# A change to a kernel

A Trainium2 kernel in raw Bass. Each change is traced through the code before it is run; then its result is given, and at the end why.

## The inputs

The reference program's inputs, by name, type and shape:

~~~text
x: float32 [2, 2048, 512]
ctx_1024: float32 [2, 154, 512]
mask_Bx1xSxS2_ik1: int32 [2, 1, 2048, 154]
L0_attn_w_qkv: float32 [1536, 512]
L0_attn_b_qkv: float32 [1536]
L0_attn_w_o: float32 [512, 512]
L0_attn_b_o: float32 [512]
L0_xattn_W_q: float32 [512, 512]
L0_xattn_b_q: float32 [512]
L0_xattn_W_k: float32 [512, 512]
L0_xattn_b_k: float32 [512]
L0_xattn_W_v: float32 [512, 512]
L0_xattn_b_v: float32 [512]
L0_xattn_W_o: float32 [512, 512]
L0_xattn_b_o: float32 [512]
L0_ffn_W_r: float32 [512, 512]
L0_ffn_W_k: float32 [512, 512]
L0_ffn_W_v: float32 [512, 512]
L0_ffn_mu_r: float32 [512]
L0_ffn_mu_k: float32 [512]
~~~

## The kernel

This version passes the check below. Parts that the changes do not touch are left out, as marked.

~~~python
import numpy as np
import concourse.bass as bass
from concourse import mybir
from concourse.alu_op_type import AluOpType as ALU
F32 = mybir.dt.float32
F32R = mybir.dt.float32r
I32 = mybir.dt.int32
ACT = mybir.ActivationFunctionType
P = 128
B, S, D = 2, 2048, 512
KT = D // P
CTX = 154
HEADS, DK = 16, D // 16
HPG = P // DK
HG = HEADS // HPG
GK = HPG * CTX
SELF_DH = 64
GT = 256
TPG = GT // P
NG = B * S // GT
GPB = NG // B
RING = 4
# ... lines 23 to 29 left out
LATE_WEIGHTS = ("cross_wo", "ffn_wk", "ffn_wr", "ffn_wv")
ROWS = ("self_bk", "self_bv_row", "self_bo", "cross_bv", "cross_bo")
class Flag:
    def __init__(self, nc, ctx, name, per=1, step=1):
        self.sem, self.per, self.step = ctx.enter_context(nc.semaphore(name)), per, step
        self.up = (self.sem, step)
    def at(self, n, k=None):
        return self.sem, (n * self.per + (self.per if k is None else k)) * self.step
class Map:
    def __init__(self, nc):
        self.nc, self.at, self.end = nc, -(-nc.sbuf_base // 32) * 32, nc.sbuf_usable_end
        self.spots = {}
    def place(self, name, shape, dtype=F32):
# ... lines 43 to 48 left out
    def pair(self, name, shape):
        return self.place(name + "_hi", shape, F32R), self.place(name + "_lo", shape, F32R)
# ... lines 51 to 54 left out
    def raw_pair(self, name, shape):
        hi = self.place(name + "_hi", shape, F32R)
        raw = self.shared(name + "_raw", shape)
        return raw, hi, self.place(name + "_lo", shape, F32R)
# ... lines 59 to 64 left out
def lower_blocks():
    return [(i, j) for i in range(KT) for j in range(i) if j * P < min(i * P, D - 2 * P)]
# ... lines 67 to 70 left out
def prologue(nc, io, mem, banks, weights, kv, m_in, xt, x_ring, place, fold_in):
    from contextlib import ExitStack
    kt, v_first, v_rest, c_row = kv[:4]
    ident, ones, col_sb = io["ident"], io["ones"], io["col_sb"]
    m_hi, m_lo = m_in[1:]
    xt_in, xt_hi, xt_lo = xt
    x_in, x_hi, x_lo = zip(*x_ring)
    ctx_t, w_k, w_v, bv_row, v_raw, x_sum = (place[x] for x in ("ctx_t", "cross_wk", "cross_wv", "bv_row", "v_raw", "x_sum"))
    f = place["fold"]
    g, t, kv_t, s_part, c_part = f["g"], f["t"], f["kv_t"], f["s_part"], f["c_part"]
    u0 = f["u"][0]
    lower = lower_blocks()
    gram = [banks[0:4], banks[4:8]]
    bk = col_sb[:, 3 * KT:4 * KT]
    rows_of = [(r, min(P, B * CTX - r)) for r in range(0, B * CTX, P)]
    TILES = B * S // P
    HALF = TILES // B
    wide = lambda name: io[name].rearrange("(k p) n -> p k n", p=P)
# ... lines 89 to 95 stand in the diff
        while row < b * CTX + P:
            n, to = min(b * CTX + P - row, P - row % P), row - b * CTX
            placements.append((v_first[to:to + n, b, :], v_raw[row % P:row % P + n, row // P, :]))
            row += n
    for j in range(HPG):
        for b in range(B):
            row = b * CTX + P
            while row < (b + 1) * CTX:
                n, to = min((b + 1) * CTX - row, P - row % P), j * DK + row - b * CTX - P
                placements.append((
# ... lines 106 to 108 left out
    with ExitStack() as ctx:
        flag = lambda name, per=1, step=1: Flag(nc, ctx, name, per, step)
        ctx_in, wv_in, wk_in, bv_in, cols_in = (
            flag(x, 1, 16) for x in ("ctx_in", "cross_wv_in", "cross_wk_in", "cross_bv_in", "cols_in"))
        x_here = [flag(f"gram_x{i}", 1, 16) for i in range(RING)]
# ... lines 114 to 117 left out
        placed = flag("kv_placed", len(placements), 16)
# ... lines 119 to 121 left out
        g_dve, g_act, g_whole = flag("g_dve", KT // 2), flag("g_act", KT // 2), flag("g_whole", len(lower))
        s_mm, s_ok, mirror_mm = flag("s_mm"), flag("s_ok"), flag("mirror_mm")
        t_mm, t_ok, s_part_ok, c_part_ok = flag("t_mm", KT), flag("t_ok", KT), flag("s_part", 1 + KT), flag("c_part", KT)
        kv_mm, kv_ok, u_mm, u_ok = flag("kv_mm"), flag("kv_ok", 2 * KT), flag("u_mm", KT), flag("u_ok", KT)
        c_mm, c_ok = flag("c_mm"), flag("c_ok")
        m_mm, m_out, m_eye, m_high, m_low = (flag(x, KT) for x in ("m_mm", "m_out", "m_eye", "m_high", "m_low"))
        def sp_program(sp):
            def load(j):
                if j >= RING:
                    sp.wait_ge(*split_lo.at(j - RING))
                    sp.wait_ge(*summed.at(j - RING))
                sp.dma_start(x_in[j % RING][:], io["x_rows"][j * P:(j + 1) * P, :]).then_inc(*x_here[j % RING].up)
            for j in range(RING):
                load(j)
            sp.dma_start(ctx_t[:], wide("ctx_cols")).then_inc(*ctx_in.up)
            sp.dma_start(w_v[:], wide("cross_wv")).then_inc(*wv_in.up)
            sp.dma_start(w_k[:], wide("cross_wk")).then_inc(*wk_in.up)
            sp.dma_start(bv_row[:], io["rows"][3:4, :].broadcast_to([P, D])).then_inc(*bv_in.up)
            sp.dma_start(col_sb[:], io["cols"]).then_inc(*cols_in.up)
            for j in range(RING, 5 * RING):
# ... lines 142 to 151 stand in the diff
            sp.dma_start(xt_in[:], wide("x_cols")[:, :, 0:GT]).then_inc(*xt_here.up)
            sp.wait_ge(*placed.at(0))
        def act_program(act):
            def high(*tiles):
                for j in tiles:
                    act.wait_ge(*x_here[j % RING].at(j // RING))
                    if j >= RING:
                        act.wait_ge(*gram_mm.at(j - RING))
                    act.activation(x_hi[j % RING][:], x_in[j % RING][:], ACT.Copy).then_inc(*split_hi.up)
            def weight_high(i):
                raw, hi, _ = weights[early[i]]
                act.wait_ge(*w_here[early[i]].at(0))
                act.activation(hi[:], raw[:], ACT.Copy).then_inc(*w_high.up)
            def take_sums(b):
                act.wait_ge(*gram_mm.at((b + 1) * HALF - 1))
                for i in range(1, KT, 2):
                    c0 = min(i * P, D - 2 * P)
                    act.activation(g[b][:, i, c0:D], gram[b][i][:, c0:D], ACT.Copy).then_inc(*g_act.up)
            high(0, 1, 2, 3, 4, 5, 6, 7)
            for name in early:
                act.dma_start(weights[name][0][:], wide(name)).then_inc(*w_here[name].up)
            for name in ("self_wv", "self_wk", "self_wo", "self_wq"):
                act.dma_start(f[name][:], wide(name)).then_inc(*fold_in.up)
            for r, name in enumerate(("self_bk", "self_bv", "self_bo")):
                act.dma_start(f[name][:], io["rows"][r:r + 1, :].broadcast_to([P, D])).then_inc(*fold_in.up)
# ... lines 177 to 187 left out
            for q in range(KT):
                act.wait_ge(*u_mm.at(0, q + 1))
                act.activation(u0[:, q, :], u_bank[q][:], ACT.Copy).then_inc(*u_ok.up)
# ... lines 191 to 193 left out
            for i in range(KT):
                act.wait_ge(*m_mm.at(0, i + 1))
                act.activation(t[0][:, i, :], m_bank[i][:], ACT.Copy).then_inc(*m_out.up)
                act.wait_ge(*m_eye.at(0, i + 1))
                act.activation(m_hi[:, i, :], t[0][:, i, :], ACT.Copy).then_inc(*m_high.up)
        def dve_program(dve):
            def low(*tiles):
                for j in tiles:
                    dve.wait_ge(*split_hi.at(j))
                    if j >= RING:
                        dve.wait_ge(*gram_mm.at(j - RING))
                    i = j % RING
                    dve.tensor_tensor(x_lo[i][:], x_in[i][:], f32(x_hi[i][:]), ALU.subtract).then_inc(*split_lo.up)
            def weight_low(i):
                raw, hi, lo = weights[early[i]]
                dve.wait_ge(*w_high.at(i))
                dve.tensor_tensor(lo[:], raw[:], f32(hi[:]), ALU.subtract).then_inc(*w_low.up)
            def take_sums(b):
                dve.wait_ge(*gram_mm.at((b + 1) * HALF - 1))
                for i in range(0, KT, 2):
                    c0 = min(i * P, D - 2 * P)
                    dve.tensor_copy(g[b][:, i, c0:D], gram[b][i][:, c0:D]).then_inc(*g_dve.up)
            def take_mirror(b):
                dve.wait_ge(*s_mm.at(b))
                dve.tensor_copy(f["s_col"][:, b, :], s_bank[b][:, 0:KT]).then_inc(*s_ok.up)
                dve.wait_ge(*mirror_mm.at(b))
                for n, (i, j) in enumerate(lower):
                    dve.tensor_copy(g[b][:, i, j * P:(j + 1) * P],
                                    mirror_bank[b][n // KT][:, n % KT * P:(n % KT + 1) * P]).then_inc(*g_whole.up)
            def take_t(*parts):
                for i in parts:
                    dve.wait_ge(*t_mm.at(0, i + 1))
                    dve.scalar_tensor_tensor(t[0][:, i, :], f["self_bv"][:], f["s_col"][:, 0, i:i + 1], t_bank[i][:],
                                             ALU.mult, ALU.add).then_inc(*t_ok.up)
            low(0, 1, 2, 3, 4, 5, 6, 7)
            dve.wait_ge(*bv_in.at(0))
            for r, (r0, rn) in enumerate(rows_of):
                dve.wait_ge(*v_mm.at(0, r + 1))
                dve.tensor_tensor(v_raw[0:rn, r, :], gram[1][r][0:rn, :], bv_row[0:rn, :],
# ... lines 233 to 258 stand in the diff
            dve.wait_ge(*cols_in.at(0))
            for q in range(KT):
                dve.wait_ge(*u_ok.at(0, q + 1))
                if q == 0:
                    dve.tensor_scalar(c_part[:], u0[:, q, :], col_sb[:, q:q + 1], None, ALU.mult).then_inc(*c_part_ok.up)
                else:
                    dve.wait_ge(*c_part_ok.at(0, q))
                    dve.scalar_tensor_tensor(c_part[:], u0[:, q, :], col_sb[:, q:q + 1], c_part[:],
                                             ALU.mult, ALU.add).then_inc(*c_part_ok.up)
# ... lines 268 to 282 stand in the diff
            pool.wait_ge(*made.at(1))
            pool.affine_select(out=ident[:], in_=ident[:], compare_op=ALU.not_equal, fill=1.0, base=0,
                               pattern=[[-1, P]], channel_multiplier=1)
            def add(j):
                b = j // HALF
                pool.wait_ge(*x_here[j % RING].at(j // RING))
                if j:
                    pool.wait_ge(*summed.at(j - 1))
                pool.tensor_tensor(x_sum[:, b, :], x_sum[:, b, :], x_in[j % RING][:], ALU.add).then_inc(*summed.up)
            for j in range(RING):
                add(j)
            pool.memset(ones[:], 1.0).then_inc(*zeroed.up)
            pool.memset(v_rest[:], 0.0).then_inc(*zeroed.up)
            for j in range(RING, 2 * RING):
# ... lines 297 to 302 left out
            for j in range(2 * RING, TILES):
                add(j)
        def pe_program(pe):
            def sums(*tiles):
                for j in tiles:
                    b, i = j // HALF, j % RING
# ... lines 309 to 311 left out
                    for r in range(KT):
                        c0 = min(r * P, D - 2 * P)
                        cols = slice(r * P, (r + 1) * P)
                        m = three_pass(pe, gram[b][r][:, c0:D], (x_hi[i][:, cols], x_lo[i][:, cols]),
                                       (x_hi[i][:, c0:D], x_lo[i][:, c0:D]), first=j % HALF == 0, last=(j + 1) % HALF == 0)
                    m.then_inc(*gram_mm.up)
            def mirror(b):
# ... lines 319 to 321 left out
                for k in range(KT):
                    m = pe.matmul(s_bank[b][:, k:k + 1], x_sum[:, b, k * P:(k + 1) * P], ones[:, 0:1], start=True, stop=True)
                m.then_inc(*s_mm.up)
                for n, (i, j) in enumerate(lower):
                    m = pe.transpose(mirror_bank[b][n // KT][:, n % KT * P:(n % KT + 1) * P],
                                     g[b][:, j, i * P:(i + 1) * P], ident[:])
                m.then_inc(*mirror_mm.up)
            def t_product(*parts):
                for i in parts:
                    for k in range(KT):
# ... lines 332 to 337 stand in the diff
            for r, (r0, rn) in enumerate(rows_of):
                for k in range(KT):
                    m = pe.matmul(gram[1][r][0:rn, :], ctx_t[:, k, r0:r0 + rn], w_v[:, k, :],
                                  start=(k == 0), stop=(k == KT - 1))
                m.then_inc(*v_mm.up)
            pe.wait_ge(*wk_in.at(0))
            for m4 in range(KT):
# ... lines 345 to 354 left out
            pe.wait_ge(*g_whole.at(0))
            pe.wait_ge(*s_ok.at(0))
            pe.wait_ge(*fold_in.at(0))
# ... lines 358 to 363 left out
            for q in range(KT):
                cols = slice(q * P, (q + 1) * P)
                for k in range(KT):
                    pe.matmul(kv_bank[:, cols], t[0][:, k, cols], f["self_wk"][:, k, cols], start=(k == 0), stop=False)
                m = pe.matmul(kv_bank[:, cols], s_part[:, cols], f["self_bk"][:, cols], start=False, stop=True)
            m.then_inc(*kv_mm.up)
            sums(24, 25, 26, 27)
            pe.wait_ge(*kv_ok.at(0))
            for q in range(KT):
# ... lines 373 to 387 stand in the diff
            dve_program(nc.vector)
            pool_program(nc.gpsimd)
            pe_program(nc.tensor)
def main_tiles(mem):
    tile = {}
    for i in range(2):
        tile[f"x1_{i}"] = mem.place(f"x1_{i}", [P, TPG, D])
    tile["q"] = mem.place("q", [P, HG, GT])
    for i in range(2):
        tile[f"prob{i}"] = mem.place(f"prob{i}", [P, TPG, GK])
    for i in range(2):
        tile[f"rest{i}"] = mem.place(f"prob_rest{i}", [P, TPG, P])
    tile["prob_t"] = mem.place("prob_t", [P, HPG + 1, GT])
    tile["ot_hi"], tile["ot_lo"] = mem.pair("o_t", [P, HG, GT])
    for i in range(2):
        tile[f"x2_{i}"] = mem.place(f"x2_{i}", [P, TPG, D])
    tile["x2t"] = mem.place("x2_t", [P, KT, 1 + GT])
    tile["diff"] = mem.place("diff", [P, KT, GT])
    tile["gate"] = mem.place("gate_then_y", [P, TPG, D])
# ... lines 407 to 409 left out
    ka_hi = mem.place("k_act_hi", [P, KT, GT], F32R)
    square = mem.shared("square", [P, KT, GT])
    tile["k_act"] = relu, square, ka_hi, mem.place("k_act_lo", [P, KT, GT], F32R)
    return tile
def layers(nc, io, mem, tile, psum, weights, kv, m_in, xt, park, fold, out):
    from contextlib import ExitStack
    kt, v_first, v_rest, c_row, bo_row = kv
    col_sb = io["col_sb"]
    g1, t1, kv_t1, u1 = (fold[x][1] for x in ("g", "t", "kv_t", "u"))
    s_col, s_part, c_part = (fold[x] for x in ("s_col", "s_part", "c_part"))
    m_raw, m_hi, m_lo = m_in
    x_in, xt_hi, xt_lo = xt
    m_park, c_park = park
    w = {name: pair[1:] for name, pair in weights.items()}
    raw = {name: pair[0] for name, pair in weights.items()}
    ident, ones = io["ident"], io["ones"]
    x_cols = io["x_cols"].rearrange("(k p) n -> p k n", p=P)
    bq = col_sb[:, 2 * KT:3 * KT]
    s_bank, t_bank, rv_bank = psum[0:3]
    d0, d1 = (x[:] for x in psum[3:5])
# ... lines 430 to 433 left out
    halves = lambda bank: bank[:].rearrange("p (k n) -> p k n", k=2)
    by_k = lambda bank: bank[:].rearrange("p (k n) -> p k n", k=KT)
    with ExitStack() as ctx:
# ... lines 437 to 441 left out
        mask_in = mem.place("mask_in", [P, TPG, CTX], I32)
        mask_add = [mem.place(f"mask_add{i}", [P, TPG, CTX]) for i in range(2)]
        norm = {k: (mem.place(f"stats_{k}", [P, TPG, 6]), mem.place(f"moments_{k}", [P, TPG, 2]),
                    mem.place(f"var_{k}", [P, TPG]), mem.place(f"rstd_{k}", [P, TPG])) for k in (1, 2, 3)}
        neg_half = mem.place("neg_half", [P, TPG])
        minus_one = mem.place("minus_one", [P, HPG])
        row_min, row_sum, row_inv = (mem.place(x, [P, 2, TPG, HPG]) for x in ("row_min", "row_sum", "row_inv"))
        two = {"y": (d1, d0), "x1": (d1, d0), "q": (d0, d1), "o": (d1, d0), "x2": (d0, d1), "k": (d0, d1), "r": (d1, d0),
               "v": (d0, d1)}
        free = [s_bank[:, i, :] for i in range(HPG)]
        last = {("o", LAST): (d0, d1), ("x2", LAST - 1): (d1, d0), ("r", LAST - 2): (d0, d1), ("r", LAST - 1): free[0:2],
# ... lines 453 to 462 stand in the diff
        fu_mm, fu_ok, fc_mm, fc_ok = flag("fold_u_mm", KT), flag("fold_u_ok", KT), flag("fold_c_mm"), flag("fold_c_ok")
        fm_mm, fm_out, fm_eye = (flag(x, KT) for x in ("fold_m_mm", "fold_m_out", "fold_m_eye"))
        m_here, c_here = flag("m_here", 1, 16), flag("c_here", 1, 16)
        m_hi_ok, m_lo_ok = flag("m_hi"), flag("m_lo")
        x_here, x_hi_ok, x_lo_ok = flag("x_here", 1, 16), flag("x_hi_ok"), flag("x_lo_ok")
        y_mm, y_sum = flag("y_mm", TPG), flag("y_sum", TPG)
        ln_stat, ln_mom, ln_ok = ({k: flag(f"{x}{k}", TPG) for k in (1, 2, 3)} for x in ("stat", "mom", "ln"))
        ln_var, ln_rstd = ({k: flag(f"{x}{k}") for k in (1, 2, 3)} for x in ("var", "rstd"))
        tr1_mm, x1t_hi_ok, x1t_lo_ok, x1_bo = flag("tr1_mm", TPG), flag("x1t_hi", TPG), flag("x1t_lo", TPG), flag("x1_bo")
# ... lines 472 to 484 left out
        parts = ((0, slice(0, D), free[2]), (1, slice(0, D // 2), free[3]), (1, slice(D // 2, D), d0))
        end_mm, end_gated, end_sum, end_stat = (flag(x, len(parts)) for x in ("end_mm", "end_gated", "end_sum", "end_stat"))
        end_mom, end_var, end_rstd, end_ok = (flag(x, TPG) for x in ("end_mom", "end_var", "end_rstd", "end_ok"))
        end_kept = flag("end_kept", TPG, 16)
        def sp_program(sp):
            def load_mask(n):
                if n:
                    sp.wait_ge(*mask_ok.at(n - 1))
                sp.dma_start(mask_in[:], io["mask"][n * GT:(n + 1) * GT, :]
# ... lines 494 to 497 left out
            def load_batch(b):
# ... lines 499 to 502 left out
                sp.wait_ge(*y_sum.at(b * GPB - 1))
# ... lines 504 to 509 left out
            sp.dma_start(bo_row[:], io["rows"][4:5, :].broadcast_to([P, D])).then_inc(*bo_here.up)
            for n in range(-1, NG + 3):
                a, e = n + 1, n - 2
                if n == 1:
                    sp.wait_ge(*fc_ok.at(0))
                    sp.dma_start(c_park, fold["c_row"][:]).then_inc(*c_parked.up)
# ... lines 516 to 522 left out
                if n == 1:
                    sp.wait_ge(*fm_eye.at(0))
                    sp.dma_start(m_park.rearrange("p (k n) -> p k n", k=KT), t1[:]).then_inc(*m_parked.up)
                    sp.wait_ge(*fm_mm.at(0))
                    sp.dma_start(raw["ffn_wv"][:], io["ffn_wv"].rearrange("(k p) n -> p k n", p=P)).then_inc(*w_here.up)
# ... lines 528 to 534 left out
        def act_program(act):
# ... lines 536 to 538 left out
            def take_u(*parts):
                for k in parts:
                    act.wait_ge(*fu_mm.at(0, k + 1))
                    act.activation(u1[:, k, :], (d1, d0)[k % 2][:], ACT.Copy).then_inc(*fu_ok.up)
            def take_m(i):
                act.wait_ge(*fm_mm.at(0, i + 1))
                act.activation(t1[:, i, :], m_bank[i], ACT.Copy).then_inc(*fm_out.up)
# ... lines 546 to 548 left out
            def x1t_high(n, t):
                act.wait_ge(*tr1_mm.at(n, t + 1))
                act.activation(xt_hi[:, :, t * P:(t + 1) * P], by_k(bank("x1", n, t)), ACT.Copy).then_inc(*x1t_hi_ok.up)
            def take_q(n, h):
# ... lines 553 to 555 left out
                for i in range(2):
                    g = 2 * h + i
                    m = act.activation(q[:, g, :], bank("q", n, h)[:, i * GT:(i + 1) * GT], ACT.Identity, bias=bq[:, g:g + 1])
                m.then_inc(*q_out.up)
            def exponentials(n, g, t):
                buf = g % 2
                act.wait_ge(*s_min.at(n, g * TPG + t + 1))
                for h in range(HPG):
# ... lines 564 to 567 left out
            def take_turned(n, g, t):
# ... lines 569 to 571 left out
                act.activation(pt[:, 0:HPG, t * P:(t + 1) * P], t_bank[:].rearrange("p (c n) -> p c n", c=HPG),
                               ACT.Copy).then_inc(*t_out.up)
            def take_rest(n, g):
                act.wait_ge(*rest_mm.at(n, g + 1))
                act.activation(pt[:, HPG, :], rest_t, ACT.Copy).then_inc(*rest_out.up)
# ... lines 577 to 581 left out
            def k_relu_half(n, h):
# ... lines 583 to 586 left out
                elif h == 0:
                    act.wait_ge(*m_parked.at(0))
                act.activation(relu[:, kt2, :], halves(bank("k", n, h)), ACT.Relu).then_inc(*k_relu.up)
# ... lines 590 to 593 left out
            def r_gate(n, t):
# ... lines 595 to 597 left out
                act.activation(gate[:, t, :], bank("r", n, t)[:], ACT.Tanh, scale=0.5).then_inc(*r_out.up)
            def turned_x2(n, t):
                act.wait_ge(*tr2_mm.at(n, t + 1))
                act.wait_ge(*carried.at(n))
                act.activation(x2t[:, :, 1 + t * P:1 + (t + 1) * P], by_k(bank("x2", n, t)),
# ... lines 603 to 606 left out
            for n in range(-1, LAST):
# ... lines 608 to 620 left out
                if live(n):
# ... lines 622 to 635 left out
                    if n == 1:
                        take_m(2)
# ... lines 638 to 674 left out
                if n == 0:
                    take_m(0)
                if n == 1:
                    take_m(3)
# ... lines 679 to 681 left out
                if n == 0:
                    take_m(1)
# ... lines 684 to 726 left out
                mix_high(LAST, g)
            for h in range(2):
                k_relu_half(LAST, h)
                k_high(LAST, h)
            for t in range(TPG):
                r_gate(LAST, t)
        def dve_program(dve):
            def weight_low():
# ... lines 735 to 744 stand in the diff
                for k in range(KT):
                    dve.wait_ge(*fs_part.at(0, k + 1))
                    dve.scalar_tensor_tensor(s_part[:], fold["self_wv"][:, k, :], s_col[:, 1, k:k + 1], s_part[:],
                                             ALU.mult, ALU.add).then_inc(*fs_part.up)
            def take_kv():
                dve.wait_ge(*fkv_mm.at(0))
                for k, r, c in head_blocks():
                    dve.tensor_copy(kv_t1[r, k, r], d0[r, c]).then_inc(*fkv_ok.up)
            def bias_u():
                for k in range(KT):
                    dve.wait_ge(*fu_ok.at(0, k + 1))
                    if k == 0:
                        dve.tensor_scalar(c_part[:], u1[:, k, :], col_sb[:, k:k + 1], None, ALU.mult).then_inc(*fc_part.up)
                    else:
                        dve.wait_ge(*fc_part.at(0, k))
                        dve.scalar_tensor_tensor(c_part[:], u1[:, k, :], col_sb[:, k:k + 1], c_part[:],
                                                 ALU.mult, ALU.add).then_inc(*fc_part.up)
            def take_c():
                dve.wait_ge(*fc_mm.at(0))
                dve.tensor_tensor(fold["c_row"][:], d1[:], fold["self_bo"][:], ALU.add).then_inc(*fc_ok.up)
            def add_one():
                for i in range(KT):
                    cols = slice(i * P, (i + 1) * P)
                    dve.wait_ge(*fm_out.at(0, i + 1))
                    dve.tensor_tensor(t1[:, i, cols], t1[:, i, cols], ident[:], ALU.add).then_inc(*fm_eye.up)
# ... lines 770 to 788 left out
            def y_finish(n, t):
# ... lines 790 to 793 left out
                dve.tensor_tensor(rows[:, t, :], bank("y", n, t)[:], c_row[:], ALU.add).then_inc(*y_sum.up)
                dve.wait_ge(*y_sum.at(n, t + 1))
                moments(1, n, t, rows)
            def x1t_low(n, t):
                cols = slice(t * P, (t + 1) * P)
                dve.wait_ge(*x1t_hi_ok.at(n, t + 1))
                dve.tensor_tensor(xt_lo[:, :, cols], by_k(bank("x1", n, t)), f32(xt_hi[:, :, cols]),
                                  ALU.subtract).then_inc(*x1t_lo_ok.up)
            def masked_min(n, g, t):
# ... lines 803 to 806 left out
                for h in range(HPG):
                    m = dve.tensor_tensor_reduce(prob[buf][:, t, h * CTX:(h + 1) * CTX],
                                                 s_bank[:, h, t * CTX:(t + 1) * CTX], mask_add[n % 2][:, t, :],
# ... lines 810 to 814 left out
            def o_finish(n, t):
# ... lines 816 to 818 left out
                dve.tensor_tensor(rows[:, t, :], bank("o", n, t)[:], x1[n % 2][:, t, :], ALU.add).then_inc(*o_sum.up)
# ... lines 820 to 834 left out
            def blend(n, g):
# ... lines 836 to 839 left out
                elif n:
# ... lines 841 to 849 left out
            def k_square(n, h):
                kt2 = slice(2 * h, 2 * h + 2)
                dve.wait_ge(*k_relu.at(n, h + 1))
                dve.scalar_tensor_tensor(square[:, kt2, :], halves(bank("k", n, h)), 0.0, relu[:, kt2, :],
# ... lines 854 to 859 left out
            def v_finish(n, t):
                dve.wait_ge(*r_out.at(n, t + 1))
                dve.wait_ge(*v_mm.at(n, t + 1))
                dve.scalar_tensor_tensor(y3[:, t, :], gate[:, t, :], 1.0, bank("v", n, t)[:], ALU.add,
# ... lines 864 to 869 left out
            def end_finish(i):
                t, cols, to = parts[i]
# ... lines 872 to 898 left out
            for n in range(-1, LAST):
# ... lines 900 to 924 left out
                    normalise(2, f, x2[f % 2])
                if live(n):
                    o_low(n, 0)
                    masked_min(n, 2, 0)
                y_finish(a, 0)
                if live(n):
                    masked_min(n, 2, 1)
# ... lines 932 to 942 stand in the diff
                    make_mask(a)
                if live(f):
                    blend(f, "r")
                x1t_low(a, 0)
# ... lines 947 to 954 stand in the diff
                    blend(f, "k")
                    carry(f + 1)
                if live(e):
                    k_low(e, 1)
                if live(f):
# ... lines 960 to 967 stand in the diff
                masked_min(a, 0, 0)
                masked_min(a, 0, 1)
                if n == 1:
                    add_one()
                if live(e):
                    v_finish(e, 0)
            v_finish(LAST - 3, 1)
# ... lines 975 to 1018 left out
            for i in range(len(parts)):
# ... lines 1020 to 1022 left out
        def pool_program(pool):
# ... lines 1024 to 1032 left out
            def weigh(n, g, t):
                buf, u = g % 2, g * TPG + t
                keys = prob[buf][:, t, :].rearrange("p (h c) -> p h c", h=HPG)
                after = rest[buf][:, t, :].rearrange("p (h c) -> p h c", h=HPG)[:, :, 0:CTX - P]
# ... lines 1037 to 1043 left out
                pool.tensor_tensor(after, keys[:, :, P:CTX], inv.broadcast_to([P, HPG, CTX - P]), ALU.mult)
                pool.tensor_tensor(keys[:, :, 0:P], keys[:, :, 0:P], inv.broadcast_to([P, HPG, P]),
# ... lines 1046 to 1050 left out
            def add_bias(n):
                rows = x1[n % 2]
                pool.wait_ge(*tr1_mm.at(n))
                pool.tensor_tensor(rows[:], rows[:], bo_row[:].unsqueeze(1).broadcast_to([P, TPG, D]),
# ... lines 1055 to 1104 left out
        def pe_program(pe):
# ... lines 1106 to 1114 left out
                    for k in range(KT):
                        m = three_pass(pe, to[:, i * GT:(i + 1) * GT], (weight[0][:, k, cols], weight[1][:, k, cols]),
                                       (mov[0][:, k, :], mov[1][:, k, :]), first=(k == 0), last=(k == KT - 1))
                return m
            def turn(to, rows, t):
                for k in range(KT):
                    m = pe.transpose(to[:, k * P:(k + 1) * P], rows[:, t, k * P:(k + 1) * P], ident[:])
                return m
# ... lines 1123 to 1129 stand in the diff
                pe.wait_ge(*ft_ok.at(0))
                pe.wait_ge(*fs_part.at(0))
                pe.wait_ge(*q_out.at(0, 1))
                for c in range(KT):
                    cols = slice(c * P, (c + 1) * P)
                    for k in range(KT):
                        pe.matmul(d0[:, cols], t1[:, k, cols], fold["self_wk"][:, k, cols], start=(k == 0), stop=False)
                    m = pe.matmul(d0[:, cols], s_part[:, cols], fold["self_bk"][:, cols], start=False, stop=True)
                m.then_inc(*fkv_mm.up)
            def fold_u(*parts):
                for c in parts:
                    if c == 0:
                        pe.wait_ge(*fkv_ok.at(0))
                        pe.wait_ge(*q_out.at(0, 2))
                    elif c >= 2:
                        pe.wait_ge(*fu_ok.at(0, c - 1))
                    pe.matmul((d1, d0)[c % 2][:], kv_t1[:, c, :], fold["self_wo"][:, c, :],
# ... lines 1147 to 1153 stand in the diff
                    pe.wait_ge(*q_out.at(1, i + 1))
                elif i == 2:
                    pe.wait_ge(*y_sum.at(2, 1))
                else:
                    pe.wait_ge(*q_out.at(2, 1))
                for c in range(KT):
                    m = pe.matmul(m_bank[i], fold["self_wq"][:, c, i * P:(i + 1) * P], u1[:, c, :],
                                  start=(c == 0), stop=(c == KT - 1))
                m.then_inc(*fm_mm.up)
            def y_product(n, t):
# ... lines 1164 to 1166 left out
                if n == GPB and t == 0:
                    pe.wait_ge(*m_lo_ok.at(0))
                if n >= 2:
                    pe.wait_ge(*o_sum.at(n - 2, t + 1))
                elif n == 1:
                    pe.wait_ge(*fu_ok.at(0, 3 + t))
                row_product(bank("y", n, t), (xt_hi, xt_lo), (m_hi, m_lo), t).then_inc(*y_mm.up)
            def x1_turn(n, t):
# ... lines 1175 to 1182 stand in the diff
                    pe.wait_ge(*x2t_out.at(0, 1))
                turn(bank("x1", n, t), x1[n % 2], t).then_inc(*tr1_mm.up)
            def q_product(n, h):
# ... lines 1186 to 1191 stand in the diff
                if n + g:
                    pe.wait_ge(*s_min.at(n, g * TPG))
                else:
                    pe.wait_ge(*ft_ok.at(0))
                for t in range(TPG):
                    for h in range(HPG):
                        rows, b = slice(h * DK, (h + 1) * DK), batch(n)
                        m = pe.matmul(s_bank[:, h, t * CTX:(t + 1) * CTX], q[rows, g, t * P:(t + 1) * P],
                                      kt[rows, g, b * CTX:(b + 1) * CTX], start=True, stop=True, skip_group_check=True)
                m.then_inc(*s_mm.up)
            def transposes(n, g, t):
# ... lines 1203 to 1206 left out
                for h in range(HPG):
# ... lines 1208 to 1215 left out
            def values(n, g):
# ... lines 1217 to 1219 left out
                for h in range(HPG):
                    pe.matmul(value[h * DK:(h + 1) * DK], v_rest[:, b, g, h * DK:(h + 1) * DK], pt[:, HPG, :],
                              start=True, stop=False, skip_group_check=True)
                for h in range(HPG):
                    cols = slice((g * HPG + h) * DK, (g * HPG + h + 1) * DK)
# ... lines 1225 to 1227 left out
            def o_product(n, t):
# ... lines 1229 to 1232 left out
                elif t == 0 and n >= 2:
                    pe.wait_ge(*v_out.at(n - 2, 2))
                elif t == 0 and n:
                    pe.wait_ge(*q_out.at(n + 1, 2))
                elif n:
# ... lines 1238 to 1240 left out
                row_product(bank("o", n, t), (ot_hi, ot_lo), w["cross_wo"], t).then_inc(*o_mm.up)
            def x2_turn(n, t):
# ... lines 1243 to 1245 left out
                elif t == 0 and n == LAST - 1:
                    pe.wait_ge(*k_sq.at(n - 1, 2))
                elif t == 0:
                    pe.wait_ge(*y_sum.at(n + 2, 2))
                elif n:
# ... lines 1251 to 1253 left out
                turn(bank("x2", n, t), x2[n % 2], t).then_inc(*tr2_mm.up)
            def k_product(n, h):
# ... lines 1256 to 1258 left out
                elif h == 0:
                    pe.wait_ge(*fm_out.at(0, 4))
                elif h == 1 and n >= LAST - 1:
                    pe.wait_ge(*v_out.at(n - 1, 2))
                elif h == 1 and n == LAST - 2:
                    pe.wait_ge(*o_sum.at(n + 1, 1))
                elif h == 1:
                    pe.wait_ge(*x1t_lo_ok.at(n + 3, 1))
                column_product(bank("k", n, h), w["ffn_wk"], mix["k"], h).then_inc(*k_mm.up)
            def r_product(n, t):
# ... lines 1269 to 1272 left out
                elif n == LAST - 1:
                    pe.wait_ge(*s_min.at(LAST))
                elif t == 0 and n == LAST - 2:
                    pe.wait_ge(*o_sum.at(n + 1, 2))
                elif t == 0:
                    pe.wait_ge(*y_sum.at(n + 3, 1))
                else:
                    pe.wait_ge(*x2t_out.at(n + 1, 1))
                row_product(bank("r", n, t), mix["r"], w["ffn_wr"], t).then_inc(*r_mm.up)
            def v_product(n, t):
# ... lines 1283 to 1287 left out
                elif n < LAST - 2:
                    pe.wait_ge(*q_out.at(n + 3, t + 1))
                elif t == 0:
# ... lines 1291 to 1293 left out
                row_product(bank("v", n, t), (ka_hi, ka_lo), w["ffn_wv"], t).then_inc(*v_mm.up)
            def end_product():
                pe.wait_ge(*ka_lo_ok.at(LAST))
                pe.wait_ge(*x2t_out.at(LAST))
                for t, cols, to in parts:
# ... lines 1299 to 1304 left out
            for n in range(-1, LAST):
# ... lines 1306 to 1320 left out
                    fold_u(2, 3)
                if live(f):
                    o_product(f, 1)
                y_product(a, 0)
                if live(n):
                    values(n, 0)
                    scores(n, 2)
# ... lines 1328 to 1338 stand in the diff
                    r_product(e, 0)
                if live(f):
                    x2_turn(f, 0)
                if live(n):
                    values(n, 1)
                if live(f):
                    x2_turn(f, 1)
                if live(e):
                    r_product(e, 1)
                x1_turn(a, 0)
                if live(n):
# ... lines 1350 to 1358 stand in the diff
                    q_product(a, 0)
                else:
                    q_product(a, 0)
                    if live(n):
                        transposes(n, 2, 1)
# ... lines 1364 to 1371 stand in the diff
                if n == 0:
                    fold_m(0)
                if n == 1:
                    fold_m(3)
                if live(e):
                    v_product(e, 0)
                if live(n):
# ... lines 1379 to 1431 left out
def decoder_layer(nc, whole, io, out):
    from contextlib import ExitStack
    m_park = nc.dram_tensor("m_scratch", (P, KT * D), F32, kind="Internal").ap()
    c_park = nc.dram_tensor("c_scratch", (P, D), F32, kind="Internal").ap()
    mem = Map(nc)
    ident = mem.place("ident", [P, P])
    ones = mem.place("ones", [P, P])
    col_sb = mem.place("cols", [P, len(COLS) * KT])
    s_col = mem.place("s_col", [P, B, KT])
    kt = mem.place("kt", [P, KT, B * CTX])
    v_first = mem.place("v_first", [P, B, D])
    v_rest = mem.place("v_rest", [P, B, HG, P])
    c_row = mem.place("c_row", [P, D])
    bo_row = mem.place("cross_bo_row", [P, D])
    weights = {name: mem.raw_pair(name, [P, KT, D]) for name in ("cross_wq",) + LATE_WEIGHTS}
    ring_at = mem.at
    m = mem.raw_pair("m", [P, KT, D])
    xt = mem.raw_pair("xt", [P, KT, GT])
    main_at, mem.at = mem.at, ring_at
    x_ring = [(mem.place(f"x_rows{i}", [P, D]), *mem.pair(f"x_rows{i}", [P, D])) for i in range(RING)]
    assert mem.at <= main_at
    mem.at = main_at
    tile = main_tiles(mem)
    kv = (kt, v_first, v_rest, c_row, bo_row)
    io = {**io, "ident": ident, "ones": ones, "col_sb": col_sb}
    KB = 1024
    square, row, narrow = [P, KT, D], [P, D], [P, KT, P]
    fold = {"self_wv": mem.over("o_t_hi", "self_wv", square), "self_wk": mem.over("x2_0", "self_wk", square),
            "self_wo": mem.over("ffn_wv_hi", "self_wo", square), "self_wq": mem.over("ffn_wv_lo", "self_wq", square),
            "self_bk": mem.over("x2_t", "self_bk", row), "self_bv": mem.over("x2_t", "self_bv", row, 2 * KB),
            "self_bo": mem.over("mix_r_hi", "self_bo", row), "c_part": mem.over("mix_r_hi", "c_part", row, 2 * KB),
            "c_row": mem.over("mix_r_lo", "c_row1", row), "s_part": mem.over("mix_r_lo", "s_part", row),
            "g": [mem.over("x1_0", "g0", square), mem.over("mix_k_hi", "g1", square)],
            "u": [mem.over("x1_0", "u0", square), mem.over("ffn_wv_hi", "u1", square)],
            "t": [mem.over("q", "t_then_m0", square), mem.over("k_act_hi", "t_then_m1", square)],
            "kv_t": [mem.over("q", "kv_t0", narrow, 8 * KB), mem.over("mix_r_lo", "kv_t1", narrow, 2 * KB)],
            "s_col": s_col}
    place = {"ctx_t": mem.over("x1_0", "ctx_t", [P, KT, B * CTX]), "cross_wk": mem.over("x1_0", "cross_wk", square, 5 * KB),
             "cross_wv": mem.over("x1_0", "cross_wv", square, 13 * KB), "bv_row": mem.over("x1_0", "bv_row", row, 21 * KB),
             "v_raw": mem.over("diff", "v_raw", [P, V_TILES, D]), "x_sum": mem.over("prob_t", "x_sum", [P, B, D]),
             "fold": fold}
    assert 5 * KB >= KT * B * CTX * 4 and mem.spots["x1_0"] + 23 * KB <= mem.spots["prob_t"]
    assert mem.spots["diff"] + V_TILES * D * 4 <= mem.spots["mix_k_hi"]
    park = (m_park, c_park)
    fold_in = Flag(nc, whole, "fold_in", 7, 16)
    with ExitStack() as ctx:
        banks = [ctx.enter_context(nc.psum_tensor(f"bank{i}", [P, D], F32)) for i in range(8)]
        prologue(nc, io, mem, banks, weights, kv, m, xt, x_ring, place, fold_in)
    with ExitStack() as ctx:
        psum = [ctx.enter_context(nc.psum_tensor(name, shape, F32)) for name, shape in
                (("scores", [P, HPG, D]), ("turned", [P, D]), ("rest_value", [P, D]), ("dense0", [P, D]),
                 ("dense1", [P, D]))]
        layers(nc, io, mem, tile, psum, weights, kv, m, xt, park, fold, out)
def kernel(**inputs):
    from contextlib import ExitStack
    import concourse.bacc as bacc
    from concourse.bass_utils import run_bass_kernel_spmd
    a = {k: np.asarray(v) for k, v in inputs.items()}
    flat = np.ascontiguousarray
    heads = D // SELF_DH
    by_head = lambda w: w.reshape((3, SELF_DH, heads) + w.shape[1:]).swapaxes(1, 2).reshape((3, D) + w.shape[1:])
    w_q, w_k, w_v = by_head(a["L0_attn_w_qkv"])
# ... lines 1494 to 1498 left out
    arrays = {
        "x_rows": flat(a["x"].reshape(B * S, D)),
        "x_cols": flat(a["x"].reshape(B * S, D).T),
        "ctx_cols": flat(a["ctx_1024"].reshape(B * CTX, D).T),
# ... lines 1503 to 1511 left out
    io = {n: nc.dram_tensor(n, v.shape, mybir.dt.from_np(v.dtype), kind="ExternalInput").ap() for n, v in arrays.items()}
    out = nc.dram_tensor("out", (B * S, D), F32, kind="ExternalOutput").ap()
    with ExitStack() as whole:
        decoder_layer(nc, whole, io, out)
    r = run_bass_kernel_spmd(nc, [arrays], core_ids=[0])
    return r.results[0]["out"].reshape(B, S, D)
~~~

## The check

Each version is built for the chip and then run in the instruction-level simulator with its race detector on. The run must end, and the outputs must be finite and agree with the reference within bounds. A version can fail by a data race, a semaphore race, a deadlock, NaN or inf, wrong values, a read of memory that it has not written, or a refusal by the build. The simulator fills memory that was never written with NaN and refuses most reads of bytes that still belong to an earlier tile.

## Change 1, to the kernel above

~~~diff
--- before.py
+++ after.py
@@ -89,7 +89,7 @@
     early = ("cross_wq",) + LATE_WEIGHTS[:-1]
     t_bank, u_bank, m_bank = ([banks[i] for i in x] for x in ((3, 0, 1, 2), (1, 2, 3, 0), (1, 2, 3, 0)))
     s_bank, mirror_bank = (banks[0], banks[4]), ((banks[1], banks[2]), (banks[5], banks[6]))
-    kv_bank, c_bank = banks[0], banks[1]
+    kv_bank, c_bank, t1_bank = banks[0], banks[7], banks[1]
     placements = []
     for b in range(B):
         row = b * CTX
@@ -142,10 +142,10 @@
                 load(j)
             sp.wait_ge(*v_sum.at(0))
             sp.wait_ge(*zeroed.at(0))
-            for dst, src in placements:
-                sp.dma_start(dst, src).then_inc(*placed.up)
             for j in range(5 * RING, TILES):
                 load(j)
+                for dst, src in placements[j - 5 * RING::TILES - 5 * RING]:
+                    sp.dma_start(dst, src).then_inc(*placed.up)
             sp.wait_ge(*gram_mm.at(TILES - 1))
             sp.wait_ge(*split_lo.at(TILES - 1))
             sp.wait_ge(*summed.at(TILES - 1))
@@ -233,26 +233,27 @@
                                   ALU.add).then_inc(*v_sum.up)
             low(*range(8, 19))
             take_sums(0)
-            low(19, 20, 21)
+            low(19)
             take_mirror(0)
-            low(22, 23)
+            low(20, 21)
             dve.wait_ge(*fold_in.at(0))
             dve.wait_ge(*s_ok.at(0))
-            take_t(0, 1)
-            weight_low(0)
-            low(24, 25)
-            take_t(2, 3)
-            weight_low(1)
-            low(26, 27)
             dve.tensor_scalar(s_part[:], f["self_bv"][:], float(S) / P, None, ALU.mult).then_inc(*s_part_ok.up)
             for k in range(KT):
                 dve.wait_ge(*s_part_ok.at(0, k + 1))
                 dve.scalar_tensor_tensor(s_part[:], f["self_wv"][:, k, :], f["s_col"][:, 0, k:k + 1], s_part[:],
                                          ALU.mult, ALU.add).then_inc(*s_part_ok.up)
+            low(22, 23)
+            take_t(0, 1)
+            weight_low(0)
+            low(24, 25)
+            weight_low(1)
+            take_t(2, 3)
+            low(26, 27)
+            weight_low(2)
             dve.wait_ge(*kv_mm.at(0))
             for q, r, c in head_blocks():
                 dve.tensor_copy(kv_t[0][r, q, r], kv_bank[r, c]).then_inc(*kv_ok.up)
-            weight_low(2)
             low(28, 29)
             weight_low(3)
             low(30, 31)
@@ -268,15 +269,19 @@
             take_sums(1)
             dve.wait_ge(*xt_high.at(0))
             dve.tensor_tensor(xt_lo[:], xt_in[:], f32(xt_hi[:]), ALU.subtract).then_inc(*xt_low.up)
-            for i in range(KT):
+            def take_m(i):
                 dve.wait_ge(*m_out.at(0, i + 1))
                 dve.tensor_tensor(t[0][:, i, i * P:(i + 1) * P], t[0][:, i, i * P:(i + 1) * P], ident[:],
                                   ALU.add).then_inc(*m_eye.up)
                 dve.wait_ge(*m_high.at(0, i + 1))
                 dve.tensor_tensor(m_lo[:, i, :], t[0][:, i, :], f32(m_hi[:, i, :]), ALU.subtract).then_inc(*m_low.up)
+            take_m(0)
             take_mirror(1)
+            take_m(1)
             dve.wait_ge(*c_mm.at(0))
             dve.tensor_tensor(c_row[:], c_bank[:], f["self_bo"][:], ALU.add).then_inc(*c_ok.up)
+            take_m(2)
+            take_m(3)
         def pool_program(pool):
             pool.memset(ident[:], 0.0).then_inc(*made.up)
             pool.memset(x_sum[:], 0.0).then_inc(*made.up)
@@ -332,6 +337,11 @@
                         m = pe.matmul(t_bank[i][:], g[0][:, k, i * P:(i + 1) * P], f["self_wv"][:, k, :],
                                       start=(k == 0), stop=(k == KT - 1))
                     m.then_inc(*t_mm.up)
+            def m_product(i):
+                for q in range(KT):
+                    m = pe.matmul(m_bank[i][:], f["self_wq"][:, q, i * P:(i + 1) * P], u0[:, q, :],
+                                  start=(q == 0), stop=(q == KT - 1))
+                m.then_inc(*m_mm.up)
             sums(0, 1, 2, 3)
             pe.wait_ge(*ctx_in.at(0))
             pe.wait_ge(*wv_in.at(0))
@@ -373,15 +383,17 @@
                 pe.matmul(u_bank[q][:], kv_t[0][:, q, :], f["self_wo"][:, q, :], start=True, stop=True).then_inc(*u_mm.up)
             sums(28, 29, 30, 31)
             pe.wait_ge(*u_ok.at(0))
-            for i in range(KT):
-                for q in range(KT):
-                    m = pe.matmul(m_bank[i][:], f["self_wq"][:, q, i * P:(i + 1) * P], u0[:, q, :],
-                                  start=(q == 0), stop=(q == KT - 1))
-                m.then_inc(*m_mm.up)
+            m_product(0)
             mirror(1)
+            m_product(1)
             pe.wait_ge(*c_part_ok.at(0))
+            pe.matmul(c_bank[:], ones[:], c_part[:], start=True, stop=True).then_inc(*c_mm.up)
+            m_product(2)
+            m_product(3)
+            pe.wait_ge(*g_whole.at(1))
             pe.wait_ge(*m_out.at(0, 1))
-            pe.matmul(c_bank[:], ones[:], c_part[:], start=True, stop=True).then_inc(*c_mm.up)
+            for k in range(KT):
+                pe.matmul(t1_bank[:], g[1][:, k, 0:P], f["self_wv"][:, k, :], start=(k == 0), stop=(k == KT - 1))
         with nc.Block():
             sp_program(nc.sync)
             act_program(nc.scalar)
@@ -453,10 +465,11 @@
                 ("r", LAST): free[0:2], ("x2", LAST): free[2:4]}
         bank = lambda kind, n, i: last.get((kind, n), two[kind])[i]
         m_bank = (d0, d1, d1, d0)
+        t1_bank = [s_bank[:, (i + 1) % KT, :] for i in range(KT)]
         flag = lambda name, per=1, step=1: Flag(nc, ctx, name, per, step)
         setup = flag("constants", 4)
         w_here, w_hi_ok, w_lo_ok, bo_here = flag("wv_here", 1, 16), flag("wv_hi"), flag("wv_lo"), flag("bo_here", 1, 16)
-        ft_mm, ft_ok = flag("fold_t_mm", KT), flag("fold_t_ok", KT)
+        ft_mm, ft_ok = flag("fold_t_mm", KT - 1), flag("fold_t_ok", KT)
         fs_part, fc_part = flag("fold_s_part", 1 + KT), flag("fold_c_part", KT)
         c_parked, m_parked = flag("c_parked", 1, 16), flag("m_parked", 1, 16)
         fkv_mm, fkv_ok = flag("fold_kv_mm"), flag("fold_kv_ok", 2 * KT)
@@ -735,10 +748,11 @@
                 dve.wait_ge(*w_hi_ok.at(0))
                 dve.tensor_tensor(w["ffn_wv"][1][:], raw["ffn_wv"][:], f32(w["ffn_wv"][0][:]),
                                   ALU.subtract).then_inc(*w_lo_ok.up)
-            def take_t():
-                for i in range(KT):
-                    dve.wait_ge(*ft_mm.at(0, i + 1))
-                    dve.scalar_tensor_tensor(t1[:, i, :], fold["self_bv"][:], s_col[:, 1, i:i + 1], s_bank[:, i, :],
+            def take_t(*parts):
+                for i in parts:
+                    if i:
+                        dve.wait_ge(*ft_mm.at(0, i))
+                    dve.scalar_tensor_tensor(t1[:, i, :], fold["self_bv"][:], s_col[:, 1, i:i + 1], t1_bank[i],
                                              ALU.mult, ALU.add).then_inc(*ft_ok.up)
             def sum_weights():
                 dve.tensor_scalar(s_part[:], fold["self_bv"][:], float(S) / P, None, ALU.mult).then_inc(*fs_part.up)
@@ -932,11 +946,13 @@
                     if n == 2:
                         weight_low()
                 y_finish(a, 1)
+                if n == -1:
+                    take_t(0)
                 normalise(1, a, x1[a % 2])
+                if n == -1:
+                    take_t(1, 2)
                 if live(n):
                     o_low(n, 1)
-                    if n == 0:
-                        take_c()
                 if live(f):
                     difference(f)
                 if a:
@@ -947,8 +963,12 @@
                 if live(n):
                     masked_min(n, 3, 0)
                 x1t_low(a, 1)
+                if n == -1:
+                    take_t(3)
                 if live(n):
                     masked_min(n, 3, 1)
+                if n == 0:
+                    take_c()
                 if live(e):
                     k_square(e, 1)
                 if live(f):
@@ -960,8 +980,6 @@
                     k_mix_low(f)
                 if live(n):
                     o_low(n, 2)
-                if n == -1:
-                    take_t()
                 if a == GPB - 1:
                     dve.wait_ge(*m_hi_ok.at(0))
                     dve.tensor_tensor(m_lo[:], m_raw[:], f32(m_hi[:]), ALU.subtract).then_inc(*m_lo_ok.up)
@@ -1123,7 +1141,7 @@
             def fold_t(*parts):
                 for i in parts:
                     for k in range(KT):
-                        m = pe.matmul(s_bank[:, i, :], g1[:, k, i * P:(i + 1) * P], fold["self_wv"][:, k, :],
+                        m = pe.matmul(t1_bank[i], g1[:, k, i * P:(i + 1) * P], fold["self_wv"][:, k, :],
                                       start=(k == 0), stop=(k == KT - 1))
                     m.then_inc(*ft_mm.up)
             def fold_kv():
@@ -1147,7 +1165,7 @@
                               start=True, stop=True).then_inc(*fu_mm.up)
             def fold_c():
                 pe.wait_ge(*fc_part.at(0))
-                pe.wait_ge(*y_sum.at(1, 1))
+                pe.wait_ge(*x1t_lo_ok.at(1, 1))
                 pe.matmul(d1[:], ones[:], c_part[:], start=True, stop=True).then_inc(*fc_mm.up)
             def fold_m(i):
                 if i < 2:
@@ -1175,8 +1193,8 @@
                 pe.wait_ge(*ln_ok[1].at(n, t + 1))
                 if t == 0 and n >= 2:
                     pe.wait_ge(*x2t_out.at(n - 2, 2))
-                elif n == 1:
-                    pe.wait_ge(*fc_ok.at(0))
+                elif t == 0 and n == 1:
+                    pe.wait_ge(*y_sum.at(n, 2))
                 if t == 1 and n >= 3:
                     pe.wait_ge(*r_out.at(n - 3, 2))
                 elif t == 1 and n == 2:
@@ -1186,6 +1204,8 @@
                 pe.wait_ge(*x1t_lo_ok.at(n))
                 if h == 1 and n >= 3:
                     pe.wait_ge(*k_sq.at(n - 3, 2))
+                elif h == 1 and n == 1:
+                    pe.wait_ge(*fc_ok.at(0))
                 column_product(bank("q", n, h), w["cross_wq"], (xt_hi, xt_lo), h).then_inc(*q_mm.up)
             def scores(n, g):
                 pe.wait_ge(*q_out.at(n, g // 2 + 1))
@@ -1328,11 +1348,9 @@
                     transposes(n, 1, 0)
                 y_product(a, 1)
                 if n == -1:
-                    fold_t(0, 1)
+                    fold_t(1, 2)
                 if live(n):
                     transposes(n, 1, 1)
-                if n == 0:
-                    fold_c()
                 if n == 1:
                     fold_m(2)
                 if live(e):
@@ -1350,9 +1368,11 @@
                     scores(n, 3)
                 x1_turn(a, 1)
                 if n == -1:
-                    fold_t(2)
+                    fold_t(3)
                 if live(n):
                     transposes(n, 2, 0)
+                if n == 0:
+                    fold_c()
                 if live(e):
                     k_product(e, 1)
                     transposes(n, 2, 1)
@@ -1364,8 +1384,6 @@
                 q_product(a, 1)
                 if live(n):
                     values(n, 2)
-                if n == -1:
-                    fold_t(3)
                 scores(a, 0)
                 if live(n):
                     transposes(n, 3, 0)
~~~

### Trace

1. The hunks in order.
 - Prologue banks: `c_bank` moves from banks[1] to banks[7]; `t1_bank` = banks[1] is new.
 - SP: the `placements` DMAs are spread over the loads j = 20..31.
 - DVE: `low`, `take_t`, `s_part`, `weight_low` are reordered; `take_m` is interleaved with `take_mirror(1)` and the `c_row` add.
 - PE prologue: `m_product` is split around `mirror(1)` and the c matmul; an extra product goes into banks[1] with no increment.
 - Layers: `t1_bank[i]` = s_bank[:, (i+1)%4]; `ft_mm` has per = 3; `take_t` and `fold_t` are split; `take_c`/`fold_c` move later; the waits of `fold_c`, `x1_turn` and `q_product` change.

2. Placements. TILES = 32, so the stride is 12 and j-20 runs 0..11; the slices `placements[0::12]` to `[11::12]` cover each entry once. `placed` counts `len(placements)` times 16, and SP still waits `placed.at(0)` after the loop. `v_sum` and `zeroed` are still waited for before the loop. The DMAs only read `v_raw` and write `v_first`/`v_rest`. Each `load(j)` waits for `split_lo` and `summed` of j-4. Closed.

3. DVE order against PE. Could the earlier `s_part` block stall? It waits for `fold_in` and `s_ok`, which before stood after `low(22,23)` and now stand ahead of it. `low(22,23)` then follows. PE issues `sums` in order with t products between, in omitted lines 358 to 363; the kv product there needs `t_ok` and `s_part_ok`. Before, `take_t(2,3)` preceded `weight_low(1)` and `low(26,27)`; now it follows `weight_low(1)`, still before `low(26,27)`. `low(22,23)` formerly came before `take_t(0,1)` and still does. `weight_low(1)` waits for `w_high.at(1)` on ACT. ACT's places for `weight_high` are left out; ACT itself waits on `gram_mm` and `x_here` there. `weight_low(2)` now precedes the kv copies, so kv_ok waits on `w_high.at(2)`. If ACT's `weight_high(2)` followed the u copies a cycle would arise: u needs kv_ok. Lines 177 to 187, before the u copies, hold ACT's sequence, and 191 to 193 follow; which one holds `weight_high(2)` is not shown. `weight_low(3)` already stood before the c_part block that waits on `u_ok`; the printed code shows no cycle.

4. `take_t(0,1)` comes after `low(22,23)`. Was `low(20,21)` before `take_mirror(0)` needed by PE's `mirror(0)`? `mirror(0)` follows some `sums` in an omitted line. Formerly `take_mirror(0)` followed `low(21)`; now it follows only `low(19)`, so DVE could wait for `mirror_mm.at(0)` while PE waits for `split_lo` of 20 or 21 if PE runs sums(20,21) before `mirror(0)`. PE lines 345 to 354 are left out and unchanged. Loads bound this too: gram for j=20 onwards uses banks[4:8], while mirror_bank[0] is banks[1], [2] and does not require them. Where `mirror(0)` stands in PE cannot be read here. The hunk does not move it. The deciding line is unseen.

5. Prologue m products. m_bank = (1,2,3,0); u_bank used the same tuple and PE waits `u_ok.at(0)`, all four. `mirror(1)` uses s_bank[1] = banks[4] and mirror banks 5, 6. `c_bank` = banks[7] was gram[1][3]. Who frees it? `take_sums(1)` on ACT copies i = 1, 3 and increments `g_act`; `mirror(1)` begins with omitted lines 319 to 321, where waits precede reads of g[1] and the reuse of banks 4 to 6. lower includes j from all rows below: for KT = 4, D-2P = 256, i=1: j=0; i=2: 0,1; i=3: 0,1 — five blocks. The transposes read g[b][:, j] for j = 0, 1, and j = 1 comes from ACT. Banks[5] and [6] come from ACT i=1 and DVE i=2. Must the wait cover g_act index 3? `Flag.at` without k waits for the full per, and g_act's per is 2. If the waits are `g_dve.at(b)`, `g_act.at(b)`, bank 7 is free. Also DVE issues `take_sums(1)` earlier than `c_part` consumers. ACT order is u copies, then omitted 191 to 193 (take_sums, xt_high), then the m copies; `m_product(0)`'s copy comes after ACT's take_sums(1), and `take_m` on DVE needs `m_high`.

6. DVE–PE cycle in the tail. DVE: take_m(0) needs m_out(1), from m_product(0), issued before mirror(1); its ACT copies need `m_eye` 1 from DVE, given first. take_mirror(1) needs s_mm, mirror_mm: PE issues them without waiting for take_m. take_m(1) follows m_product(1). c matmul needs `c_part_ok`, which stands before take_sums(1) on DVE. DVE's c_row needs c_mm, then take_m(2), (3). PE then waits `g_whole.at(1)` (given in take_mirror(1)) and `m_out.at(0,1)`. No cycle.

7. The new product writes banks[1], which m_bank[0] held; ACT's copy of m_bank[0] carries `m_out` 1, waited for. The other reader of banks[1] is mirror 0 and u, both done. g[1] sits at mix_k_hi; take_sums and take_mirror(1) fill all of row blocks' column 0:P: block k=0 column 0 from take_sums (c0=0), k=1 column 0 from mirror, k=2,3 likewise. For k=1, c0 = min(128,256) = 128, so column block 0 is mirrored; correct. The waits: `g_whole.at(1)` counts 10 on DVE in-order increments; DVE's own take_sums precede them, and ACT's take_sums were waited for by mirror(1). `f["self_wv"]` was waited for by `fold_in`.

8. Does the layers block see this product? The prologue PSUM tensors are released and the next stack allocates "scores" [P, HPG, D]: HPG = 128/32 = 4, so four banks, 0 to 3. s_bank[:, 1] is bank 1, equal to t1_bank[0] = s_bank[:, (0+1)%4]. The Block's end joins the engines before the next one. t1 with i=0 is then read by DVE `take_t(0)` with no semaphore. The matmul has no `then_inc`; does the Block boundary guarantee its completion, visible to the detector? The Trainium skill says completion is signalled by an engine increment or by a drain. The prologue's other last instructions, such as `m_low` and `c_ok` by DVE, are likewise read later by PE in layers (`m_lo` in y_product with no wait printed for n<GPB), so a Block end must order all engines for the passing code to work. A matmul is handled by the same drain.

9. Layers n=-1. DVE: take_t(0) writes t1[:,0] over k_act_hi, disjoint from g1 at mix_k_hi. take_t(1,2) waits `ft_mm.at(0,1)` and `(0,2)`; take_t(3) waits 3. PE: fold_t(1,2) then fold_t(3): 3 increments, per = 3. Banks: i=1 → 2, i=2 → 3, i=3 → 0. Nobody else writes s_bank before `scores(a,0)`. scores(0,0) waits `ft_ok.at(0)`, all 4, before it overwrites; DVE runs take_t(3) before masked_min(0,0,0). PE order: y_product, fold_t(1,2), x1_turn(0,0), x1_turn(0,1), fold_t(3), q. DVE: y_finish, take_t(0), normalise, take_t(1,2), x1t_low(0), x1t_low(1), take_t(3). No cycle: x1_turn needs ln_ok, from normalise, before take_t(1,2). fold_t reads self_wv over o_t_hi; ot_hi is written in tile 0 later.

10. n=0, a=1. two: x1 → (d1,d0), y → (d1,d0), q → (d0,d1), u → d1,d0. PE: fold_u(2,3) puts u2 in d1, u3 in d0; y_product(1,t) waits `fu_ok` 3+t. x1_turn(1,0) into d1 formerly waited fc_ok; now `y_sum.at(1,2)`, while ln_ok(1,1) covers y_sum(1,1); y(1,0) in d1 is read by y_finish(1,0). x1_turn(1,1) into d0: ln_ok(1,2) implies y_sum of t=1; `fc_ok` is no longer needed there. fold_c into d1 after x1_turn(1,1): waits `x1t_lo_ok.at(1,1)`, the last reader of x1 t=0 in d1, itself after x1t_high by `x1t_hi_ok`. q_product(1,0) writes d0 after `x1t_lo_ok.at(1)`; q_product(1,1) writes d1 after `fc_ok`. Correct.

11. Who gives fc_ok? take_c comes after masked_min(0,3,1), before x1t... PE's fold_c stands before q_product(1,1). masked_min(0,3,1) needs scores(0,3), which PE issued before x1_turn(1,1). `weigh` and prob buffers: masked_min(0,3) needs prob[1] freed by transposes(0,1), issued earlier. x1t_low(1,1) needs tr1 t=1, issued before fold_c. No cycle. c_part comes from bias_u after fu_ok, placed earlier on DVE. c_part/c_row1 sit over mix_r_hi/mix_r_lo: blend(0,"r") must write mix_r after c_row1 is parked. For n=0, f = n-1 = -1 is not live, so blend(f) first runs at n=1, and SP parks at n=1 after fc_ok; the elided wait is unchanged. Closed.

12. fold_m(0) at the end of n=0 uses m_bank[0] = d0 and waits `q_out.at(1, 1)`; fold_m(1) d1 waits q_out(1,2). Both follow c in d1. Good.

13. Weighing. Every printed bank reuse is covered by a wait or by the Block's end. The riskiest access is `take_t(0)` reading bank 1 across the Block end without a semaphore, which the Block's end orders; next is `take_mirror(0)` moved before low(20), whose partner line is unseen. The forecast is a pass.

Verdict before the run: it passes the check (chance of passing: 75 in 100).

### Result

The version read memory that it had not written, or went out of bounds.

~~~text
RuntimeError: Attempt to read data for psum tensor scores (id: 9) accessed memory that's potentially conflicting with
  - bank1 (line 1496, 
~~~

## Trying a fix

The message says that a read through "scores" (id 9) touches bytes of bank1; the line 1496 stands on bank1's item, and the text is cut after it. The prologue's last product writes banks[1] through `t1_bank[:]`. That tensor's stack closes, and "scores" takes the four first banks. At n = -1, `take_t(0)` reads `t1_bank[0]`, which is `s_bank[:, 1, :]`, before any write to that bank through "scores". The Block end orders the accesses but does not make the old bytes belong to the new tensor. The added `take_t(0)` sets this off. A repair can consume the product through banks[1]. Adding the bias in the prologue keeps the early product; part 0 of `t[1]` then crosses in SBUF, through the handle both phases share. Parts 1 to 3 are written through "scores" first.

~~~diff
--- before.py
+++ after.py
@@ -283,4 +283,8 @@
             take_m(2)
             take_m(3)
+            dve.wait_ge(*s_ok.at(1))
+            dve.wait_ge(*t_mm.at(1, 1))
+            dve.scalar_tensor_tensor(t[1][:, 0, :], f["self_bv"][:], f["s_col"][:, 1, 0:1], t1_bank[:],
+                                     ALU.mult, ALU.add).then_inc(*t_ok.up)
         def pool_program(pool):
             pool.memset(ident[:], 0.0).then_inc(*made.up)
@@ -394,5 +398,6 @@
             pe.wait_ge(*m_out.at(0, 1))
             for k in range(KT):
-                pe.matmul(t1_bank[:], g[1][:, k, 0:P], f["self_wv"][:, k, :], start=(k == 0), stop=(k == KT - 1))
+                m = pe.matmul(t1_bank[:], g[1][:, k, 0:P], f["self_wv"][:, k, :], start=(k == 0), stop=(k == KT - 1))
+            m.then_inc(*t_mm.up)
         with nc.Block():
             sp_program(nc.sync)
@@ -470,5 +475,5 @@
         setup = flag("constants", 4)
         w_here, w_hi_ok, w_lo_ok, bo_here = flag("wv_here", 1, 16), flag("wv_hi"), flag("wv_lo"), flag("bo_here", 1, 16)
-        ft_mm, ft_ok = flag("fold_t_mm", KT - 1), flag("fold_t_ok", KT)
+        ft_mm, ft_ok = flag("fold_t_mm", KT - 1), flag("fold_t_ok", KT - 1)
         fs_part, fc_part = flag("fold_s_part", 1 + KT), flag("fold_c_part", KT)
         c_parked, m_parked = flag("c_parked", 1, 16), flag("m_parked", 1, 16)
@@ -751,6 +756,5 @@
             def take_t(*parts):
                 for i in parts:
-                    if i:
-                        dve.wait_ge(*ft_mm.at(0, i))
+                    dve.wait_ge(*ft_mm.at(0, i))
                     dve.scalar_tensor_tensor(t1[:, i, :], fold["self_bv"][:], s_col[:, 1, i:i + 1], t1_bank[i],
                                              ALU.mult, ALU.add).then_inc(*ft_ok.up)
@@ -947,6 +951,4 @@
                         weight_low()
                 y_finish(a, 1)
-                if n == -1:
-                    take_t(0)
                 normalise(1, a, x1[a % 2])
                 if n == -1:
~~~

The product is now read through banks[1] after `t_mm` reaches 5, and `s_ok` at 2 covers its scalar. The layers take three parts, so `ft_ok` counts three. PE reaches the product without waiting for the new DVE instruction, so no cycle arises. The risks are a left-out user of the k_act_hi bytes in the prologue, a left-out wait on an `ft_ok` count, and the unseen place of `mirror(0)` against `low(20, 21)`. They look smaller than the chance of a pass. Chance of passing: 80 in 100.

The patched version passed the check.

The run confirms that reading the product through `banks[1]` in the prologue removes the refusal, and that three counts on `ft_ok` suffice; the patched version was not run on a chip. The patch cures the fault and keeps the early product. It gives up the place of `take_t(0)` after `y_finish(a, 1)`: that work, with its waits on `s_ok` and `t_mm`, now stands before the prologue's Block end. No hunk was run alone.

## Why change 1 failed

The rule comes from the check's own text: most reads of bytes that still belong to an earlier tile are refused, whatever orders the two accesses. Before the change, `fold_t` wrote all four parts of `s_bank` within the layers block, and `take_t` read each part only after its count on `ft_mm`. So every part had a write through the tensor that was then read.

On a chip the data would likely be there even in the failing version: the PSUM page of the Trainium skill says that nothing resets PSUM data within a process.

The trace in hindsight. Step 8 went wrong. It asked "Does the layers block see this product?", noted that "The prologue PSUM tensors are released and the next stack allocates "scores"", and then tested only completion at the Block's end. It assumed that equal addresses suffice. The check's sentence on bytes of an earlier tile, with `nc.psum_tensor(f"bank{i}", ...)` in one stack and `"scores"` in the next, showed the refusal before the run. Step 13 repeated the gap by calling the access ordered. The place of `mirror(0)`, which step 4 could not read, caused no deadlock: the patched version keeps `take_mirror(0)` after `low(19)` and passes.

Step 7's list of the other readers of `banks[1]`, "mirror 0 and u", is short: `gram[0][1]` and `t_bank[2]` are that bank too, and both are read before the u products. Step 8 counts `c_ok` among results read later by PE, while `c_row` is read by DVE in `y_finish`. Step 11 puts `take_c` "before x1t...", but in the kernel both `x1t_low(a, 0)` and `x1t_low(a, 1)` precede it.

To carry over. When a change carries a value in PSUM or SBUF from one allocation scope into the next, check that the reader uses the tensor under which the bytes were written, because this simulator tracks ownership by tensor as well as by address.
